# A change to a kernel

A Trainium2 kernel in raw Bass. Each change is traced through the code before it is run; then its result is given, and at the end why.

## The inputs

From the reference program:

~~~python
kernel_name = 'mk_xattn_ffn_d1_seqx_r4_7ee2a3'
~~~

The reference program's inputs, by name, type and shape:

~~~text
x: float32 [8, 512, 256]
ctx_1024: float32 [8, 64, 256]
mask_Bx1xSxS2_ik1: int32 [8, 1, 512, 64]
L0_xattn_WQ: float32 [256, 256]
L0_xattn_bQ: float32 [256]
L0_xattn_WK: float32 [256, 256]
L0_xattn_bK: float32 [256]
L0_xattn_WV: float32 [256, 256]
L0_xattn_bV: float32 [256]
L0_xattn_WO: float32 [256, 256]
L0_xattn_bO: float32 [256]
L0_ffn_gate_w: float32 [2, 256]
L0_ffn_w1: float32 [2, 256, 1024]
L0_ffn_b1: float32 [2, 1024]
L0_ffn_w2: float32 [2, 1024, 256]
L0_ffn_b2: float32 [2, 256]
L0_ffn_sw1: float32 [256, 1024]
L0_ffn_sb1: float32 [1024]
L0_ffn_sw2: float32 [1024, 256]
L0_ffn_sb2: float32 [256]
~~~

## The kernel

This version passes the check below. Parts that the changes do not touch are left out, as marked.

~~~python
import concourse.bass as bass
from concourse import mybir
# ... lines 3 to 8 stand in the diff
AX = mybir.AxisListType
P = 128
def attention_and_routed_ffn(nc, x, ctx, mask, WQ, bQ, WK, bK, WV, bV, WO, bO,
                             gate_w, w1, b1, w2, b2, sw1, sb1, sw2, sb2, out):
    B, S, C = x.shape
    KEYS = ctx.shape[1]
    H, D = 16, 16
    E, HID = w1.shape[0], w1.shape[3]
    KC = C // P
    TB = S // P
    NT = B * TB
    HC = HID // P
# ... lines 21 to 23 left out
    ROW = C + 1
# ... lines 25 to 39 left out
    with es:
        def sb(name, shape, dt=F32):
            return es.enter_context(nc.sbuf_tensor(name, shape, dt))
        def sem(name):
            return es.enter_context(nc.semaphore(name))
        X = sb("X", [P, NT, C])
# ... lines 46 to 52 left out
        xh = sb("xh", [P, TB, C])
        xT = sb("xT", [P, KC, S])
# ... lines 55 to 57 left out
        Zn = sb("Zn", [P, TB, C])
        ZT = xT
        row = sb("row", [P, TB, ROW])
        stage1 = sb("stage1", [P, KC, HID])
        stage2 = sb("stage2", [P, HC, C])
        a1h = sb("a1h", [P, KC, HID], F32R)
        a1l = sb("a1l", [P, KC, HID], F32R)
        a2h = sb("a2h", [P, HC, C], F32R)
        a2l = sb("a2l", [P, HC, C], F32R)
        x2h = sb("x2h", [P, KC, S], F32R)
        x2l = sb("x2l", [P, KC, S], F32R)
        hf = sb("hf", [P, 2, S])
        hh = sb("hh", [P, HC, S], F32R)
        hl = sb("hl", [P, HC, S], F32R)
# ... lines 72 to 81 left out
        gw_b = sb("gw_b", [P, E, C])
        crow = sb("crow", [P, E, C])
        crow_cur = sb("crow_cur", [P, C])
        bq_c = sb("bq_c", [P, KC])
        bk_c = sb("bk_c", [P, KC])
        b1_c = sb("b1_c", [P, E, HC])
# ... lines 88 to 95 stand in the diff
        tok_f = sb("tok_f", [P, NT])
        tok_r = sb("tok_r", [P, NT])
        tile_i = sb("tile_i", [P, ROUTED], I32)
        tile_f = sb("tile_f", [P, ROUTED])
# ... lines 100 to 103 left out
        stA, stB = sb("stA", [P, TB, 6]), sb("stB", [P, TB, 6])
        mvA, mvB = sb("mvA", [P, TB, 2]), sb("mvB", [P, TB, 2])
        rsA, rsB = sb("rsA", [P, TB]), sb("rsB", [P, TB])
        rv, rt = sb("rv", [P, TB]), sb("rt", [P, TB])
# ... lines 108 to 115 stand in the diff
        ids = sb("ids", [P, TB], I32)
        ps = es.enter_context(nc.psum_tensor("ps", [P, 8, 512], F32))
        U = [ps[:, 0, :], ps[:, 1, :]]
        Sb = ps[:, 2:4, :]
        A = [ps[:, 4, :], ps[:, 5, :]]
# ... lines 121 to 128 stand in the diff
            t_ctx t_k t_v t_const t_T1 t_q t_s t_PT t_z t_ZT t_wo t_rank t_T2 t_up t_down""".split()
        s = {n: sem(n) for n in names}
        def halves(bank):
            return bank.rearrange("p (j c) -> p j c", c=C)
        rbc = [hf[:, :, :].rearrange("p a n -> p (a n)").rearrange("p (c m) -> p c m", m=P),
               row[:, :, :].rearrange("p a n -> p (a n)")[:, 0:HC * P].rearrange("p (c m) -> p c m", m=P)]
        w2e = X[:, NT // 2:NT, :].rearrange("p (e j) c -> p e j c", e=E)
        block = es.enter_context(nc.Block())
        @block.sync
        def _(sp):
# ... lines 139 to 144 left out
            sp.dma_start(w2e, w2.rearrange("e p j c -> p e j c")).then_inc(s["d_w2e"], 16)
# ... lines 146 to 152 left out
            sp.wait_ge(s["p_fill"], 2)
            sp.dma_start(sorted_rows.rearrange("(p r) c -> p r c", p=P),
                         fill[:, :].unsqueeze(1).broadcast_to([P, SLOTS // P, ROW])).then_inc(s["d_fill"], 16)
            sp.wait_ge(s["t_const"], 2)
# ... lines 157 to 163 left out
            def routed_in(t):
                e = sp.value_load(exp_i[0:1, bass.ds(t, 1)], min_val=0, max_val=E - 1)
# ... lines 166 to 169 left out
                sp.wait_ge(s["p_ids"], t + 1)
# ... lines 171 to 174 left out
                sp.wait_ge(s["p_rgc"], t + 1)
                sp.dma_start(crow_cur[:], crow[:, bass.ds(e, 1), :].rearrange("p e c -> p (e c)")).then_inc(s["d_crow"], 16)
            with sp.Fori(0, B - 1) as b:
# ... lines 178 to 182 left out
            with sp.Fori(1, ROUTED) as t:
# ... lines 184 to 187 left out
        def _(pool):
            g = nc.gpsimd
            g.memset(ones[:], 1.0).then_inc(s["p_ident"], 1)
            g.memset(dmask[:], 1.0).then_inc(s["p_ident"], 1)
            pool.wait_ge(s["p_ident"], 2)
            g.affine_select(out=ident[:], in_=ones[:], compare_op=ALU.is_equal, fill=0.0, base=0,
                            pattern=[[-1, P]], channel_multiplier=1).then_inc(s["p_ident"], 1)
            g.affine_select(out=tri[:], in_=ones[:], compare_op=ALU.is_gt, fill=0.0, base=0,
                            pattern=[[1, P]], channel_multiplier=-1).then_inc(s["p_ident"], 1)
            pool.wait_ge(s["p_ident"], 4)
            for r in range(2):
                g.affine_select(out=dmask[64 * r:64 * r + 64, :], in_=dmask[64 * r:64 * r + 64, :], compare_op=ALU.is_ge,
                                fill=0.0, base=0, pattern=[[-D, 4]], channel_multiplier=1).then_inc(s["p_dmask"], 1)
            pool.wait_ge(s["p_dmask"], 2)
            for r in range(2):
                g.affine_select(out=dmask[64 * r:64 * r + 64, :], in_=dmask[64 * r:64 * r + 64, :], compare_op=ALU.is_ge,
                                fill=0.0, base=D - 1, pattern=[[D, 4]], channel_multiplier=-1).then_inc(s["p_dmask"], 1)
            pool.wait_ge(s["p_dmask"], 4)
            g.memset(vblk[:], 0.0).then_inc(s["p_vz"], 1)
            pool.wait_ge(s["p_vz"], 1)
            vv = vblk[:, :, :].rearrange("p b (r w) -> p b r w", w=ZW)
            g.memset(vv[0:KEYS, :, :, D:D + 1], 1.0).then_inc(s["p_vz"], 1)
            g.memset(vv[KEYS:P, :, :, ZW - 1:ZW], 1.0).then_inc(s["p_vz"], 1)
            pool.wait_ge(s["p_vz"], 3)
            pool.wait_ge(s["d_mask"], 16)
            g.tensor_scalar(cap[:], cap[:, :, :].bitcast(I32), 0.0, -2e30, ALU.is_equal, ALU.mult).then_inc(s["p_cap0"], 1)
            pool.wait_ge(s["p_cap0"], 1)
            g.tensor_scalar(cap[:], cap[:], 1e30, MASKED, ALU.add, ALU.max).then_inc(s["p_cap"], 1)
            g.iota(tok_i[:], pattern=[[S, B], [1, TB]], base=0, channel_multiplier=TB).then_inc(s["p_tabs"], 1)
            g.iota(ord_i[:], pattern=[[P, NT]], base=0, channel_multiplier=1).then_inc(s["p_tabs"], 1)
            g.iota(tile_i[:], pattern=[[S, ROUTED]], base=0, channel_multiplier=0).then_inc(s["p_tabs"], 1)
            g.memset(sel[:], 0.0).then_inc(s["p_sel0"], 1)
            g.memset(R[:], 0.0).then_inc(s["p_sel0"], 1)
            g.memset(fill[:, 0:C], 0.0).then_inc(s["p_fill"], 1)
            g.memset(fill[:, C:ROW].bitcast(I32), NOBODY).then_inc(s["p_fill"], 1)
            def keys_of(b):
                pool.wait_ge(s["v_kT"], 2)
                pool.wait_ge(s["p_dmask"], 4)
                pool.wait_ge(s["v_vb"], 16)
                pool.wait_ge(s["p_vz"], 3)
                pool.wait_ge(s["d_x"], b * 16 + 16)
                pool.wait_ge(s["d_vec"], 7 * 16)
                pool.wait_ge(s["v_xh"], b + 1)
                g.tensor_tensor(X[:, bass.ds(b * TB, TB), :], X[:, bass.ds(b * TB, TB), :],
                                bo_b[:, :].unsqueeze(1).broadcast_to([P, TB, C]), ALU.add).then_inc(s["p_xb"], 1)
            def keys_build(b, first):
# ... lines 234 to 236 left out
                g.tensor_tensor(kblk[:], kT[:, :, bass.ds(b * KEYS, KEYS)].unsqueeze(2).broadcast_to([P, KC, 4, KEYS]),
                                dmask[:, :].unsqueeze(1).unsqueeze(3).broadcast_to([P, KC, 4, KEYS]),
                                ALU.mult).then_inc(s["p_kb"], 1)
                g.tensor_copy(vcur[:], vblk[:, bass.ds(b, 1), :].rearrange("p b w -> p (b w)")).then_inc(s["p_kb"], 1)
            def subtract_max(b, i):
                pool.wait_ge(s["v_max"], b * 4 + i + 1)
# ... lines 243 to 251 stand in the diff
                pool.wait_ge(s["d_fill"], 16)
                pool.wait_ge(s["p_rowid"], f + 1)
                pool.wait_ge(s["v_slot"], f + 1)
                for j in range(TB):
                    g.indirect_dma_start(out=sorted_rows, out_offset=bass.IndirectOffsetOnAxis(ap=slot_i[:, j:j + 1], axis=0),
                                         in_=row[:, j, :], in_offset=None).then_inc(s["d_scat"], 16)
                pool.wait_ge(s["d_scat"], f * 64 + 64)
            def attention(b, first):
# ... lines 260 to 281 stand in the diff
            pool.wait_ge(s["p_vz"], 3)
            attention(0, True)
# ... lines 284 to 291 stand in the diff
            g.memset(rg[:, 2:4, :], 0.0).then_inc(s["p_rgc"], 1)
            pool.wait_ge(s["p_ids"], 1)
            with pool.Fori(0, ROUTED) as t:
                pool.compute_val(t * 16 + 16)
                pool.wait_ge(s["d_xg"], 16)
                pool.wait_ge(s["d_xg"], t * 16 + 16)
                g.tensor_copy(ids[:], xg[:, :, C].bitcast(I32)).then_inc(s["p_ids"], 1)
                pool.compute_val(t + 2)
                pool.wait_ge(s["d_res"], 16 * B)
                pool.wait_ge(s["p_ids"], t + 2)
                for j in range(TB):
                    g.indirect_dma_start(out=rg[:, j, :], out_offset=None, in_=resid,
                                         in_offset=bass.IndirectOffsetOnAxis(ap=ids[:, j:j + 1], axis=0),
                                         bounds_check=N - 1, oob_is_err=False).then_inc(s["d_rg"], 16)
# ... lines 306 to 313 stand in the diff
                    pool.wait_ge(s["v_y"], t * 4 + (4 * B + j + 1))
                    g.indirect_dma_start(out=outf, out_offset=bass.IndirectOffsetOnAxis(ap=ids[:, j:j + 1], axis=0),
                                         in_=rg[:, j, :], in_offset=None,
                                         bounds_check=N - 1, oob_is_err=False).then_inc(s["d_out"], 16)
                pool.wait_ge(s["d_out"], t * 64 + 64)
        @block.scalar
        def _(act):
# ... lines 321 to 326 left out
            act.dma_start(gw_b[:], gate_w.partition_broadcast(P)).then_inc(s["d_vec"], 16)
            act.dma_start(crow[:], b2.partition_broadcast(P)).then_inc(s["d_vec"], 16)
            act.dma_start(crow_cur[:], sb2.partition_broadcast(P)).then_inc(s["d_vec"], 16)
            act.dma_start(b1_cur[:], sb1).then_inc(s["d_b1"], 16)
# ... lines 331 to 337 stand in the diff
                    a.activation(qT[:, m, :], A[m], ACT.Identity, bias=bq_c[:, m:m + 1]).then_inc(s["a_qT"], 1)
            def expo(b, i):
                act.wait_ge(s["p_sub"], b * 4 + i + 1)
                a.activation(SC[:, i % 2, :], SC[:, i % 2, :], ACT.Exp).then_inc(s["a_exp"], 1)
            def probs_T(b, i):
                for hlf in range(2):
                    act.wait_ge(s["t_PT"], b * 8 + 2 * i + hlf + 1)
                    if i > 0 and hlf == 0:
                        act.wait_ge(s["t_z"], b * 4 + i)
                    a.activation(PT[:, 4 * hlf:4 * hlf + 4, :].rearrange("p a n -> p (a n)"), A[hlf], ACT.Copy).then_inc(s["a_PT"], 1)
            def z_T(b):
                for k in range(KC):
                    act.wait_ge(s["t_ZT"], b * 2 + k + 1)
                    a.activation(ZT[:, k, :], A[k], ACT.Copy).then_inc(s["a_ZT"], 1)
            def ffn_in_high(f):
                for k in range(KC):
                    act.wait_ge(s["t_T2"], f * 2 + k + 1)
                    a.activation(x2h[:, k, :], A[k], ACT.Copy).then_inc(s["a_x2h"], 1)
# ... lines 356 to 403 stand in the diff
            act.wait_ge(s["d_stage1"], 32)
            a.activation(a1h[:], stage1[:], ACT.Copy).then_inc(s["a_w1h"], 1)
            def routed(t, last):
                f = t + B
                ffn_in_high(f)
                act.wait_ge(s["d_b1"], t * 16 + 32)
                for c in range(HC):
                    hidden(f, c)
                    if c == 2:
                        act.wait_ge(s["d_stage2"], t * 16 + 32)
                        act.wait_ge(s["t_down"], f * 4)
                        a.activation(a2h[:], stage2[:], ACT.Copy).then_inc(s["a_w2h"], 1)
                if not last:
                    act.wait_ge(s["d_stage1"], t * 16 + 48)
                    a.activation(a1h[:], stage1[:], ACT.Copy).then_inc(s["a_w1h"], 1)
            with act.Fori(0, ROUTED - 1) as t:
# ... lines 420 to 422 left out
        def _(dve):
            v = nc.vector
            def inverse_root(b, mv, rs, done):
                v.tensor_scalar(rv[:], mv[:, :, 1], EPS, None, ALU.add).then_inc(done, 1)
                dve.wait_ge(done, b * RSTEPS + 1)
                v.tensor_scalar(rs[:, :].bitcast(I32), rv[:, :].bitcast(I32), -0.5, float(0x5F3759DF),
                                ALU.mult, ALU.add).then_inc(done, 1)
                dve.wait_ge(done, b * RSTEPS + 2)
                for k in range(NEWTON):
                    v.tensor_tensor(rt[:], rs[:], rs[:], ALU.mult).then_inc(done, 1)
                    dve.wait_ge(done, b * RSTEPS + 3 * k + 3)
                    v.scalar_tensor_tensor(out=rt[:], in0=rt[:], scalar=-0.5, in1=rv[:], op0=ALU.mult, op1=ALU.mult).then_inc(done, 1)
                    dve.wait_ge(done, b * RSTEPS + 3 * k + 4)
                    v.scalar_tensor_tensor(out=rs[:], in0=rt[:], scalar=1.5, in1=rs[:], op0=ALU.add, op1=ALU.mult).then_inc(done, 1)
                    dve.wait_ge(done, b * RSTEPS + 3 * k + 5)
            def norm1(b):
# ... lines 439 to 442 left out
                last.then_inc(s["v_st1"], 1)
                dve.compute_val(b + 1)
                dve.wait_ge(s["v_st1"], 1)
                dve.wait_ge(s["v_st1"], b + 1)
                for i in range(TB):
                    last = v.bn_aggr(mvA[:, i, :], stA[:, i, :])
                last.then_inc(s["v_mv1"], 1)
                dve.wait_ge(s["v_mv1"], b + 1)
                inverse_root(b, mvA, rsA, s["v_rs1"])
                if not isinstance(b, int) or b > 0:
                    dve.wait_ge(s["t_T1"], b * 2)
                for i in range(TB):
                    last = v.tensor_scalar(xh[:, i, :], X[:, bass.ds(b * TB + i, 1), :].rearrange("p a c -> p (a c)"),
                                           mvA[:, i, 0:1], rsA[:, i:i + 1], ALU.subtract, ALU.mult)
                last.then_inc(s["v_xh"], 1)
            def masked_max(b, i, first):
                dve.wait_ge(s["t_s"], b * 4 + i + 1)
                if i >= 2:
                    dve.wait_ge(s["t_PT"], b * 8 + 2 * i - 2)
                elif not first:
                    dve.wait_ge(s["t_PT"], b * 8 - 4 + 2 * i)
                sc = SC[:, i % 2, :].rearrange("p (h k) -> p h k", k=KEYS)
                v.tensor_tensor(sc, Sb.rearrange("p s (h k) -> p (s h) k", k=KEYS),
                                cap[:, bass.ds(b * TB + i, 1), :].broadcast_to([P, H, KEYS]), ALU.min).then_inc(s["v_min"], 1)
                dve.wait_ge(s["v_min"], b * 4 + i + 1)
                v.tensor_reduce(mx[:, i % 2, :], sc, AX.X, ALU.max).then_inc(s["v_max"], 1)
            def normalise(b, i):
                dve.wait_ge(s["t_z"], b * 4 + i + 1)
                z = Zb[i % 2][:, 0:H * (D + 1)].rearrange("p (h w) -> p h w", w=D + 1)
                v.reciprocal(rec[:, i % 2, :], z[:, :, D]).then_inc(s["v_rec"], 1)
                dve.wait_ge(s["v_rec"], b * 4 + i + 1)
                v.tensor_tensor(Zn[:, i, :].rearrange("p (h d) -> p h d", d=D), z[:, :, 0:D],
                                rec[:, i % 2, :].unsqueeze(2).broadcast_to([P, H, D]), ALU.mult).then_inc(s["v_zn"], 1)
            def attended(b):
                dve.wait_ge(s["p_xb"], b + 1)
                for h in range(2):
                    dve.wait_ge(s["t_wo"], b * 2 + h + 1)
                    xs = X[:, bass.ds(b * TB + 2 * h, 2), :]
                    v.tensor_tensor(xs, halves(A[h]), xs, ALU.add).then_inc(s["v_x1"], 1)
            def norm2(b, first):
                dve.wait_ge(s["v_x1"], 2)
                dve.wait_ge(s["v_x1"], b * 2 + 2)
# ... lines 485 to 494 left out
                inverse_root(b, mvB, rsB, s["v_rs2"])
                if not first:
                    dve.wait_ge(s["d_scat"], b * 64)
                    dve.wait_ge(s["t_T2"], b * 2)
# ... lines 499 to 515 stand in the diff
                r = Zb[1][:, 0:TB]
                v.scalar_tensor_tensor(out=slotA[:], in0=r, scalar=-1.0, in1=tok_f[:, bass.ds(f * TB, TB)],
                                       op0=ALU.mult, op1=ALU.add).then_inc(s["v_sa"], 1)
                v.tensor_tensor(slotB[:], sel[:, 0:TB], tok_r[:, bass.ds(f * TB, TB)], ALU.mult).then_inc(s["v_sb"], 1)
                v.tensor_reduce(rsum[:], sel[:, 0:TB], AX.X, ALU.add).then_inc(s["v_rsum"], 1)
                dve.wait_ge(s["v_sa"], f + 1)
# ... lines 522 to 535 stand in the diff
                v.tensor_tensor(xs, U[d % 2][:, 0:C], xs, ALU.add).then_inc(s["v_y"], 1)
            def split_low(w):
                if w == 1:
                    v.tensor_tensor(a1l[:], stage1[:], a1h[:, :, :].bitcast(F32), ALU.subtract).then_inc(s["v_w1l"], 1)
                else:
                    v.tensor_tensor(a2l[:], stage2[:], a2h[:, :, :].bitcast(F32), ALU.subtract).then_inc(s["v_w2l"], 1)
# ... lines 542 to 579 stand in the diff
                for d in range(2):
                    last = v.tensor_copy(ctxT2[:, k, :, d, :], src)
                last.then_inc(s["v_ctxT"], 1)
            norm1(0)
            dve.wait_ge(s["d_vec"], 8 * 16)
            for m in range(KC):
                dve.wait_ge(s["t_k"], m + 1)
                v.tensor_scalar(kT[:, m, :], Zb[m], bk_c[:, m:m + 1], 0.25, ALU.add, ALU.mult).then_inc(s["v_kT"], 1)
            dve.wait_ge(s["p_vz"], 3)
            vb = vblk[:, :, :].rearrange("p b (r o w) -> p b r o w", o=2, w=D + 1)
            vbank = [U[0], U[1], Sb[:, 0, :], Sb[:, 1, :]]
            for b in range(B):
# ... lines 592 to 594 left out
                for o in range(2):
                    q = slice(64 * o, 64 * o + 64)
                    v.tensor_tensor(vb[q, b, :, o, 0:D], src[q, :, o, :], bias[q, :, o, :], ALU.add).then_inc(s["v_vb"], 1)
            v.tensor_scalar(rb1[:], b1_c[:], 0.0, None, ALU.max).then_inc(s["v_rb1"], 1)
            dve.wait_ge(s["p_tabs"], 3)
            v.tensor_copy(tok_f[:], ord_i[:]).then_inc(s["v_tok"], 1)
            v.tensor_copy(tile_f[:], tile_i[:])
            dve.wait_ge(s["v_tok"], 1)
            v.tensor_scalar(tok_r[:], tok_f[:], -1.0, float(SLOTS - 1), ALU.mult, ALU.add).then_inc(s["v_tokr"], 1)
            v.tensor_tensor(crow_cur[:], crow_cur[:], crow[:, 0, :], ALU.add).then_inc(s["v_cvec"], 1)
            dve.wait_ge(s["v_cvec"], 1)
            v.tensor_tensor(crow_cur[:], crow_cur[:], crow[:, 1, :], ALU.add).then_inc(s["v_cvec"], 1)
            dve.wait_ge(s["v_cvec"], 2)
            dve.wait_ge(s["v_tokr"], 1)
            dve.wait_ge(s["p_cap"], 1)
            dve.wait_ge(s["p_sel0"], 2)
            attention(0, True, False)
            for e in range(E):
                dve.wait_ge(s["t_const"], e + 1)
                v.tensor_tensor(crow[:, 1 - e, :], U[e][:, 0:C], crow_cur[:], ALU.add).then_inc(s["v_crow"], 1)
            dve.wait_ge(s["a_w1h"], 1)
            split_low(1)
            dve.wait_ge(s["a_w2h"], 1)
            split_low(2)
# ... lines 619 to 633 stand in the diff
            for d in range(TB):
                shared_out(B - 1, d)
# ... lines 636 to 642 stand in the diff
                if not last:
                    dve.wait_ge(s["a_w1h"], t + 3)
                    split_low(1)
                    ffn_in_low(f + 1)
                dve.wait_ge(s["p_rgc"], t + 2)
                for d in range(TB):
                    dve.wait_ge(s["t_down"], f * 4 + d + 1)
                    v.tensor_tensor(rg[:, d, :], U[d % 2][:, 0:C], rg[:, d, :], ALU.add).then_inc(s["v_y"], 1)
            with dve.Fori(0, ROUTED - 1) as t:
                routed(t, False)
            routed(ROUTED - 1, True)
# ... lines 654 to 666 stand in the diff
                    pe.wait_ge(s["a_xT"], b * 2 + 2)
                    for k in range(KC):
                        last = T.matmul(A[m], wq[:, k, P * m:P * m + P], xT[:, k, :], start=(k == 0), stop=(k == KC - 1))
                    last.then_inc(s["t_q"], 1)
            def scores(b, i, first):
                if i == 0:
                    pe.wait_ge(s["a_qT"], b * 2 + 2)
                    pe.wait_ge(s["p_kb"], b * 2 + 2)
                    if not first:
                        pe.wait_ge(s["v_min"], b * 4)
                else:
                    pe.wait_ge(s["v_min"], b * 4 + i)
                for k in range(KC):
                    for st in range(2):
                        q = slice(64 * st, 64 * st + 64)
                        last = T.matmul(Sb[:, st, C * k:C * k + C], qT[q, k, P * i:P * i + P],
                                        kblk[q, k, :, :].rearrange("p j n -> p (j n)"), start=True, stop=True)
                last.then_inc(s["t_s"], 1)
            def probs_T(b, i, first):
                pe.wait_ge(s["a_exp"], b * 4 + i + 1)
                if i > 0:
                    pe.wait_ge(s["a_PT"], b * 8 + 2 * i)
                elif not first:
                    pe.wait_ge(s["v_x2l"], b * 2)
                for hlf in range(2):
                    for j in range(4):
                        q = 4 * hlf + j
                        last = T.transpose(A[hlf][:, P * j:P * j + P], SC[:, i % 2, P * q:P * q + P], ident[:])
                    last.then_inc(s["t_PT"], 1)
            def values(b, i, first):
                pe.wait_ge(s["a_PT"], b * 8 + 2 * i + 2)
                if i >= 2:
                    pe.wait_ge(s["v_zn"], b * 4 + i - 1)
                elif not first:
                    pe.wait_ge(s["v_zn"], b * 4 - 1 + i)
                    pe.wait_ge(s["v_slot"], b)
                for st in range(2):
                    for k in range(KC):
                        for jj in range(2):
                            q = (st * 2 + k) * 2 + jj
                            r = 4 * k + 2 * st + jj
                            last = T.matmul(Zb[i % 2][:, ZW * r:ZW * r + ZW], PT[:, q, :], vcur[:, ZW * r:ZW * r + ZW],
                                            start=True, stop=True)
                last.then_inc(s["t_z"], 1)
            def z_T(b):
                pe.wait_ge(s["v_zn"], b * 4 + 4)
                pe.wait_ge(s["a_PT"], b * 8 + 8)
                for k in range(KC):
                    for i in range(TB):
                        last = T.transpose(A[k][:, P * i:P * i + P], Zn[:, i, P * k:P * k + P], ident[:])
                    last.then_inc(s["t_ZT"], 1)
            def project_out(b):
                pe.wait_ge(s["a_ZT"], b * 2 + 2)
                for h in range(2):
                    for j in range(2):
                        i = 2 * h + j
                        for k in range(KC):
                            last = T.matmul(A[h][:, C * j:C * j + C], ZT[:, k, P * i:P * i + P], wo[:, k, :],
                                            start=(k == 0), stop=(k == KC - 1))
                    last.then_inc(s["t_wo"], 1)
            def rank(f):
                pe.wait_ge(s["v_sel"], f + 1)
# ... lines 729 to 736 stand in the diff
            def ffn_in_T(f, src):
                for k in range(KC):
                    for i in range(TB):
                        last = T.transpose(A[k][:, P * i:P * i + P], src[:, i, P * k:P * k + P], ident[:])
                    last.then_inc(s["t_T2"], 1)
            def shared_in_T(f):
                pe.wait_ge(s["v_row"], f * 4 + 4)
                pe.wait_ge(s["a_qT"], f * 2 + 4)
                ffn_in_T(f, row)
            def up(f, c, routed=False):
                if c == 0:
                    pe.wait_ge(s["v_x2l"], f * 2 + 2)
                if c < 2 and routed:
                    pe.wait_ge(s["v_y"], f * 4 - 1 + c)
                if c >= 2:
                    pe.wait_ge(s["a_hf"], f * 8 + c - 1)
                n = 0
                for k in range(KC):
                    for w, xx in ((a1h, x2h), (a1h, x2l), (a1l, x2h)):
                        last = T.matmul(U[c % 2], w[:, k, P * c:P * c + P], xx[:, k, :], start=(n == 0), stop=(n == 3 * KC - 1))
                        n += 1
# ... lines 758 to 764 stand in the diff
                    pe.wait_ge(s["v_y"], f * 4 + d - 1)
                n = 0
                for c in range(HC):
                    for hid, w in ((hh, a2h), (hh, a2l), (hl, a2h)):
# ... lines 769 to 823 stand in the diff
            pe.wait_ge(s["d_ctx"], 16)
            for k in range(KC):
                for j in range(TB):
                    last = T.transpose(A[k][:, P * j:P * j + P], ctx_nat[:, j, P * k:P * k + P], ident[:])
                last.then_inc(s["t_ctx"], 1)
            pe.wait_ge(s["d_wk"], 16)
            for m in range(KC):
                pe.wait_ge(s["v_ctxT"], 2)
                for k in range(KC):
                    last = T.matmul(Zb[m].rearrange("p (b n) -> p b n", n=KEYS), wk[:, k, P * m:P * m + P], ctxT2[:, k, :, 0, :],
# ... lines 834 to 836 left out
            vbank = [U[0], U[1], Sb[:, 0, :], Sb[:, 1, :]]
            for b in range(B):
                for k in range(KC):
                    last = T.matmul(vbank[b // 2][:, (b % 2) * C:(b % 2) * C + C], ctxT2[:, k, b, :, :].rearrange("p d n -> p (d n)"),
                                    wv[:, k, :], start=(k == 0), stop=(k == KC - 1))
                if b % 2 == 1:
# ... lines 843 to 859 stand in the diff
            pe.wait_ge(s["v_x2l"], f * 2 + 2)
            ffn_in_T(B, xg)
            for d in range(TB):
                down(f, d)
            def routed(t, last):
                f = t + B
                pe.wait_ge(s["v_w1l"], t + 2)
                for c in range(HC):
                    up(f, c, True)
                if not last:
                    pe.wait_ge(s["d_xg"], t * 16 + 32)
                    pe.wait_ge(s["v_x2l"], f * 2 + 2)
                    ffn_in_T(f + 1, xg)
                pe.wait_ge(s["v_w2l"], t + 2)
                for d in range(TB):
                    down(f, d)
            with pe.Fori(0, ROUTED - 1) as t:
# ... lines 877 to 882 left out
def _laid_out(name, a):
# ... lines 884 to 888 left out
    if short in ("bQ", "bK", "sb1"):
        return a.reshape(-1, P).T
# ... lines 891 to 911 left out
~~~

## The check

Each version is built for the chip and then run in the instruction-level simulator with its race detector on. The run must end, and the outputs must be finite and agree with the reference within bounds. A version can fail by a data race, a semaphore race, a deadlock, NaN or inf, wrong values, a read of memory that it has not written, or a refusal by the build. The simulator fills memory that was never written with NaN and refuses most reads of bytes that still belong to an earlier tile.

## Change 1, to the kernel above

~~~diff
--- before.py
+++ after.py
@@ -3,6 +3,7 @@
 from contextlib import ExitStack
 F32 = mybir.dt.float32
 F32R = mybir.dt.float32r
+BF16 = mybir.dt.bfloat16
 I32 = mybir.dt.int32
 ALU = mybir.AluOpType
 ACT = mybir.ActivationFunctionType
@@ -88,8 +89,8 @@
         b1_cur = sb("b1_cur", [P, HC])
         rb1 = sb("rb1", [P, E, HC])
         ident = sb("ident", [P, P])
-        tri = sb("tri", [P, P])
-        ones = sb("ones", [P, P])
+        tri = sb("tri", [P, P], BF16)
+        ones = sb("ones", [P, P], BF16)
         dmask = sb("dmask", [P, 4])
         tok_i = sb("tok_i", [P, NT], I32)
         ord_i = sb("ord_i", [P, NT], I32)
@@ -108,8 +109,8 @@
         mx = sb("mx", [P, 2, H])
         rec = sb("rec", [P, 2, H])
         gsc = sb("gsc", [P, TB, E])
-        sel = sb("sel", [P, TB + 1])
-        R = sb("R", [P, 1])
+        sel = sb("sel", [P, TB + 1], BF16)
+        R = sb("R", [P, TB + 1], BF16)
         rsum = sb("rsum", [P, 1])
         slotA, slotB = sb("slotA", [P, TB]), sb("slotB", [P, TB])
         slot_i = sb("slot_i", [P, TB], I32)
@@ -121,8 +122,8 @@
         Zb = [ps[:, 6, :], ps[:, 7, :]]
         names = """d_x d_ctx d_wk d_wv d_wq d_wo d_mask d_vec d_w2e d_stage1 d_stage2 d_b1 d_fill d_res
             d_scat d_xg d_rg d_crow d_out
-            p_ident p_dmask p_tabs p_cap0 p_cap p_fill p_vz p_kb p_xb p_sub p_rowid p_hl p_ids p_rgc p_sel0
-            v_ctxT v_kT v_vb v_tok v_tokr v_cvec v_rb1 v_crow0 v_crow v_st1 v_mv1 v_rs1 v_xh v_min v_max v_x2l v_hh
+            p_ident p_dmask p_tabs p_cap0 p_cap p_fill p_vz p_kb p_xb p_sub p_rowid p_ids p_rgc p_sel0
+            v_ctxT v_kT v_vb v_tok v_tokr v_cvec v_rb1 v_crow0 v_crow v_st1 v_mv1 v_rs1 v_xh v_min v_max v_x2l v_hh v_hl
             v_rec v_zn v_y v_x1 v_st2 v_mv2 v_rs2 v_row v_gate v_sel v_sa v_sb v_slot v_rsum v_R v_n0 v_exp
             v_expi v_w1l v_w2l v_rbx
             a_rbc a_xT a_qT a_exp a_PT a_ZT a_x2h a_hf a_w1h a_w2h
@@ -243,9 +244,6 @@
                 sc = SC[:, i % 2, :].rearrange("p (h k) -> p h k", k=KEYS)
                 g.tensor_tensor(sc, sc, mx[:, i % 2, :].unsqueeze(2).broadcast_to([P, H, KEYS]),
                                 ALU.subtract).then_inc(s["p_sub"], 1)
-            def hidden_low(f, c):
-                pool.wait_ge(s["v_hh"], f * 8 + c + 1)
-                g.tensor_tensor(hl[:, c, :], hf[:, c % 2, :], hh[:, c, :].bitcast(F32), ALU.subtract).then_inc(s["p_hl"], 1)
             def scatter(f):
                 pool.wait_ge(s["v_row"], f * 4 + 4)
                 g.tensor_copy(row[:, :, C].bitcast(I32), tok_i[:, bass.ds(f * TB, TB)]).then_inc(s["p_rowid"], 1)
@@ -260,22 +258,11 @@
                 keys_build(b, first)
                 keys_of(b)
                 subtract_max(b, 0)
+                subtract_max(b, 1)
                 if not first:
                     scatter(b - 1)
-                    hidden_low(b - 1, 0)
-                    hidden_low(b - 1, 1)
-                subtract_max(b, 1)
-                if not first:
-                    hidden_low(b - 1, 2)
-                    hidden_low(b - 1, 3)
-                    hidden_low(b - 1, 4)
                 subtract_max(b, 2)
-                if not first:
-                    hidden_low(b - 1, 5)
-                    hidden_low(b - 1, 6)
                 subtract_max(b, 3)
-                if not first:
-                    hidden_low(b - 1, 7)
             pool.wait_ge(s["v_kT"], 2)
             pool.wait_ge(s["p_dmask"], 4)
             pool.wait_ge(s["v_vb"], 16)
@@ -284,8 +271,6 @@
             with pool.Fori(1, B) as b:
                 attention(b, False)
             scatter(B - 1)
-            for c in range(HC):
-                hidden_low(B - 1, c)
             pool.wait_ge(s["t_ctx"], 2)
             pool.wait_ge(s["t_v"], 4)
             g.memset(rg[:, 0:2, :], 0.0).then_inc(s["p_ids"], 1)
@@ -306,8 +291,6 @@
                 pool.wait_ge(s["d_rg"], t * 64 + 64)
                 pool.wait_ge(s["d_crow"], t * 16 + 16)
                 g.tensor_tensor(rg, rg, crow_cur[:, :].unsqueeze(1).broadcast_to([P, TB, C]), ALU.add).then_inc(s["p_rgc"], 1)
-                for c in range(HC):
-                    hidden_low(t + B, c)
                 for j in range(TB):
                     pool.compute_val(t * 4 + (4 * B + j + 1))
                     pool.wait_ge(s["v_y"], 4 * B)
@@ -331,7 +314,8 @@
             def queries_T(b):
                 for k in range(KC):
                     act.wait_ge(s["t_T1"], b * 2 + k + 1)
-                    a.activation(xT[:, k, :], A[k], ACT.Copy).then_inc(s["a_xT"], 1)
+                    act.wait_ge(s["t_wo"], b * 2)
+                    a.activation(xT[:, k, :], Sb[:, k, :], ACT.Copy).then_inc(s["a_xT"], 1)
             def project_q(b):
                 for m in range(KC):
                     act.wait_ge(s["t_q"], b * 2 + m + 1)
@@ -356,48 +340,52 @@
             def hidden(f, c):
                 act.wait_ge(s["t_up"], f * 8 + c + 1)
                 if c >= 2:
-                    act.wait_ge(s["p_hl"], f * 8 + c - 1)
+                    act.wait_ge(s["v_hl"], f * 8 + c - 1)
                 a.activation(hf[:, c % 2, :], U[c % 2], ACT.Relu, bias=b1_cur[:, c:c + 1]).then_inc(s["a_hf"], 1)
-            def attention(b, first):
-                queries_T(b)
+            def attention(b, first, last):
                 project_q(b)
                 if not first:
-                    ffn_in_high(b - 1)
+                    f = b - 1
+                    ffn_in_high(f)
+                    hidden(f, 0)
                 expo(b, 0)
                 if not first:
-                    hidden(b - 1, 0)
-                    hidden(b - 1, 1)
-                    hidden(b - 1, 2)
+                    hidden(f, 1)
+                    hidden(f, 2)
+                probs_T(b, 0)
                 expo(b, 1)
                 if not first:
-                    hidden(b - 1, 3)
-                probs_T(b, 0)
-                if not first:
-                    hidden(b - 1, 4)
+                    hidden(f, 3)
+                    hidden(f, 4)
                 expo(b, 2)
-                if not first:
-                    hidden(b - 1, 5)
                 probs_T(b, 1)
                 if not first:
-                    hidden(b - 1, 6)
-                    hidden(b - 1, 7)
+                    hidden(f, 5)
+                probs_T(b, 2)
                 expo(b, 3)
-                probs_T(b, 2)
+                if not first:
+                    hidden(f, 6)
+                    hidden(f, 7)
                 probs_T(b, 3)
                 z_T(b)
+                if not last:
+                    queries_T(b + 1)
             act.wait_ge(s["d_vec"], 8 * 16)
             act.wait_ge(s["v_rb1"], 1)
             for e in range(E):
                 a.activation(rbc[e], rb1[:, e, :].unsqueeze(2).broadcast_to([P, HC, P]), ACT.Copy).then_inc(s["a_rbc"], 1)
-            attention_first = True
-            attention(0, attention_first)
+            for k in range(KC):
+                act.wait_ge(s["t_T1"], k + 1)
+                a.activation(xT[:, k, :], Sb[:, k, :], ACT.Copy).then_inc(s["a_xT"], 1)
+            attention(0, True, False)
             act.wait_ge(s["d_stage1"], 16)
             a.activation(a1h[:], stage1[:], ACT.Copy).then_inc(s["a_w1h"], 1)
             act.wait_ge(s["d_stage2"], 16)
             a.activation(a2h[:], stage2[:], ACT.Copy).then_inc(s["a_w2h"], 1)
             act.wait_ge(s["d_b1"], 16)
-            with act.Fori(1, B) as b:
-                attention(b, False)
+            with act.Fori(1, B - 1) as b:
+                attention(b, False, False)
+            attention(B - 1, False, True)
             ffn_in_high(B - 1)
             for c in range(HC):
                 hidden(B - 1, c)
@@ -499,17 +487,15 @@
                 for i in range(TB):
                     v.tensor_scalar(row[:, i, 0:C], X[:, bass.ds(b * TB + i, 1), :].rearrange("p a c -> p (a c)"),
                                     mvB[:, i, 0:1], rsB[:, i:i + 1], ALU.subtract, ALU.mult).then_inc(s["v_row"], 1)
-            def gate(b, first):
+            def gate(b, e):
                 dve.wait_ge(s["v_row"], b * 4 + 4)
-                for e in range(E):
-                    for i in range(TB):
-                        if e > 0:
-                            dve.wait_ge(s["v_gate"], b * 8 + i + 1)
-                        v.tensor_tensor_reduce(out=Zn[:, i, :], in0=row[:, i, 0:C], in1=gw_b[:, e, :], scale=1.0, scalar=0.0,
-                                               op0=ALU.mult, op1=ALU.add, accum_out=gsc[:, i, e:e + 1]).then_inc(s["v_gate"], 1)
+                for i in range(TB):
+                    if e > 0:
+                        dve.wait_ge(s["v_gate"], b * 8 + i + 1)
+                    v.tensor_tensor_reduce(out=Zn[:, i, :], in0=row[:, i, 0:C], in1=gw_b[:, e, :], scale=1.0, scalar=0.0,
+                                           op0=ALU.mult, op1=ALU.add, accum_out=gsc[:, i, e:e + 1]).then_inc(s["v_gate"], 1)
+            def choose(b):
                 dve.wait_ge(s["v_gate"], b * 8 + 8)
-                if not first:
-                    dve.wait_ge(s["t_rank"], b)
                 v.tensor_tensor(sel[:, 0:TB], gsc[:, :, 1], gsc[:, :, 0], ALU.is_gt).then_inc(s["v_sel"], 1)
             def slots(f):
                 dve.wait_ge(s["t_rank"], f + 1)
@@ -522,14 +508,16 @@
                 dve.wait_ge(s["v_sb"], f + 1)
                 v.tensor_tensor(slot_i[:], slotA[:], slotB[:], ALU.add).then_inc(s["v_slot"], 1)
                 dve.wait_ge(s["v_rsum"], f + 1)
-                v.tensor_tensor(R[:], R[:], rsum[:], ALU.add).then_inc(s["v_R"], 1)
+                v.tensor_tensor(R[:], R[:], rsum[:, :].broadcast_to([P, TB + 1]), ALU.add).then_inc(s["v_R"], 1)
             def ffn_in_low(f):
                 for k in range(KC):
                     dve.wait_ge(s["a_x2h"], f * 2 + k + 1)
                     v.tensor_tensor(x2l[:, k, :], A[k], x2h[:, k, :].bitcast(F32), ALU.subtract).then_inc(s["v_x2l"], 1)
-            def hidden_high(f, c, first=False):
+            def hidden_split(f, c):
                 dve.wait_ge(s["a_hf"], f * 8 + c + 1)
                 v.tensor_copy(hh[:, c, :], hf[:, c % 2, :]).then_inc(s["v_hh"], 1)
+                dve.wait_ge(s["v_hh"], f * 8 + c + 1)
+                v.tensor_tensor(hl[:, c, :], hf[:, c % 2, :], hh[:, c, :].bitcast(F32), ALU.subtract).then_inc(s["v_hl"], 1)
             def shared_out(f, d):
                 dve.wait_ge(s["t_down"], f * 4 + d + 1)
                 xs = X[:, bass.ds(f * TB + d, 1), :].rearrange("p a c -> p (a c)")
@@ -542,38 +530,42 @@
             def attention(b, first, last):
                 masked_max(b, 0, first)
                 if not first:
-                    slots(b - 1)
-                    ffn_in_low(b - 1)
-                    hidden_high(b - 1, 0)
-                    hidden_high(b - 1, 1)
+                    f = b - 1
+                    ffn_in_low(f)
                 masked_max(b, 1, first)
                 if not first:
-                    for c in (2, 3, 4):
-                        hidden_high(b - 1, c)
+                    gate(f, 0)
+                    hidden_split(f, 0)
+                    gate(f, 1)
+                    hidden_split(f, 1)
+                    choose(f)
+                    hidden_split(f, 2)
+                masked_max(b, 2, first)
+                if not first:
+                    slots(f)
                 normalise(b, 0)
-                masked_max(b, 2, first)
-                if not first:
-                    hidden_high(b - 1, 5)
+                if not first:
+                    hidden_split(f, 3)
+                    hidden_split(f, 4)
+                masked_max(b, 3, first)
+                if not first:
+                    hidden_split(f, 5)
                 normalise(b, 1)
-                if not first:
-                    hidden_high(b - 1, 6)
-                masked_max(b, 3, first)
-                if not first:
-                    hidden_high(b - 1, 7)
-                normalise(b, 2)
-                if not first:
-                    shared_out(b - 1, 0)
                 if not last:
                     norm1(b + 1)
+                if not first:
+                    hidden_split(f, 6)
+                    hidden_split(f, 7)
+                normalise(b, 2)
                 normalise(b, 3)
                 if not first:
-                    shared_out(b - 1, 1)
-                    shared_out(b - 1, 2)
+                    shared_out(f, 0)
+                    shared_out(f, 1)
+                    shared_out(f, 2)
                 attended(b)
                 if not first:
-                    shared_out(b - 1, 3)
+                    shared_out(f, 3)
                 norm2(b, first)
-                gate(b, first)
             for k in range(KC):
                 dve.wait_ge(s["t_ctx"], k + 1)
                 src = A[k].rearrange("p (b n) -> p b n", n=KEYS)
@@ -619,15 +611,18 @@
             with dve.Fori(1, B - 1) as b:
                 attention(b, False, False)
             attention(B - 1, False, True)
+            ffn_in_low(B - 1)
+            gate(B - 1, 0)
+            gate(B - 1, 1)
+            choose(B - 1)
             slots(B - 1)
             v.tensor_scalar(n0[:], Zb[1][:, TB:TB + 1], -1.0, float(N), ALU.mult, ALU.add).then_inc(s["v_n0"], 1)
             dve.wait_ge(s["v_n0"], 1)
             v.tensor_scalar(exp_f[:], tile_f[:], n0[:, 0:1], None, ALU.is_ge).then_inc(s["v_exp"], 1)
             dve.wait_ge(s["v_exp"], 1)
             v.tensor_copy(exp_i[:], exp_f[:]).then_inc(s["v_expi"], 1)
-            ffn_in_low(B - 1)
             for c in range(HC):
-                hidden_high(B - 1, c)
+                hidden_split(B - 1, c)
             dve.wait_ge(s["a_w1h"], 2)
             split_low(1)
             ffn_in_low(B)
@@ -636,7 +631,7 @@
             def routed(t, last):
                 f = t + B
                 for c in range(HC):
-                    hidden_high(f, c)
+                    hidden_split(f, c)
                     if c == 2:
                         dve.wait_ge(s["a_w2h"], t + 2)
                         split_low(2)
@@ -654,13 +649,11 @@
         @block.tensor
         def _(pe):
             T = nc.tensor
-            def transposed_queries(b, first):
+            def transposed_queries(b):
                 pe.wait_ge(s["v_xh"], b + 1)
-                if not first:
-                    pe.wait_ge(s["v_x1"], b * 2)
                 for k in range(KC):
                     for i in range(TB):
-                        last = T.transpose(A[k][:, P * i:P * i + P], xh[:, i, P * k:P * k + P], ident[:])
+                        last = T.transpose(Sb[:, k, P * i:P * i + P], xh[:, i, P * k:P * k + P], ident[:])
                     last.then_inc(s["t_T1"], 1)
             def project_q(b):
                 for m in range(KC):
@@ -729,8 +722,7 @@
                 pe.wait_ge(s["v_zn"], f * 4 + 4)
                 o = Zb[1]
                 T.matmul(o[:, 0:TB + 1], tri[:], sel[:], start=True, stop=False)
-                for j in range(TB + 1):
-                    T.matmul(o[:, j:j + 1], ones[:], R[:], start=False, stop=False)
+                T.matmul(o[:, 0:TB + 1], ones[:], R[:], start=False, stop=False)
                 for j in range(1, TB + 1):
                     last = T.matmul(o[:, j:TB + 1], ones[:], sel[:, 0:TB + 1 - j], start=False, stop=(j == TB))
                 last.then_inc(s["t_rank"], 1)
@@ -758,7 +750,7 @@
                 last.then_inc(s["t_up"], 1)
             def down(f, d):
                 if d == 0:
-                    pe.wait_ge(s["p_hl"], f * 8 + 8)
+                    pe.wait_ge(s["v_hl"], f * 8 + 8)
                 if d < 2:
                     pe.wait_ge(s["a_hf"], f * 8 + 7 + d)
                 else:
@@ -769,55 +761,58 @@
                         last = T.matmul(U[d % 2][:, 0:C], hid[:, c, P * d:P * d + P], w[:, c, :], start=(n == 0), stop=(n == 3 * HC - 1))
                         n += 1
                 last.then_inc(s["t_down"], 1)
-            def attention(b, first):
-                transposed_queries(b, first)
+            def attention(b, first, last):
+                if not first:
+                    pe.wait_ge(s["v_x1"], b * 2)
                 project_q(b)
                 scores(b, 0, first)
-                f = b - 1
+                if not first:
+                    f = b - 1
+                    shared_in_T(f)
+                scores(b, 1, first)
+                if not first:
+                    for c in range(3):
+                        up(f, c)
+                probs_T(b, 0, first)
+                scores(b, 2, first)
                 if not first:
                     rank(f)
-                    shared_in_T(f)
-                    up(f, 0)
-                    up(f, 1)
-                scores(b, 1, first)
-                if not first:
-                    up(f, 2)
                     up(f, 3)
-                probs_T(b, 0, first)
+                values(b, 0, first)
                 if not first:
                     up(f, 4)
-                values(b, 0, first)
-                scores(b, 2, first)
+                probs_T(b, 1, first)
+                scores(b, 3, first)
                 if not first:
                     up(f, 5)
-                probs_T(b, 1, first)
+                values(b, 1, first)
+                probs_T(b, 2, first)
                 if not first:
                     up(f, 6)
-                values(b, 1, first)
-                scores(b, 3, first)
-                if not first:
                     up(f, 7)
-                probs_T(b, 2, first)
-                if not first:
-                    down(f, 0)
                 values(b, 2, first)
                 if first:
                     pe.wait_ge(s["d_w2e"], 16)
                     pe.wait_ge(s["a_rbc"], 2)
                     for e in range(E):
                         for c in range(HC):
-                            last = T.matmul(U[e][:, 0:C], rbc[e][:, c, :], w2e[:, e, c, :], start=(c == 0), stop=(c == HC - 1))
-                        last.then_inc(s["t_const"], 1)
+                            last_mm = T.matmul(U[e][:, 0:C], rbc[e][:, c, :], w2e[:, e, c, :], start=(c == 0), stop=(c == HC - 1))
+                        last_mm.then_inc(s["t_const"], 1)
                 probs_T(b, 3, first)
                 if not first:
+                    down(f, 0)
+                values(b, 3, first)
+                if not first:
                     down(f, 1)
-                values(b, 3, first)
                 z_T(b)
                 if not first:
                     down(f, 2)
                 if first:
                     pe.wait_ge(s["d_wo"], 16)
                 project_out(b)
+                if not last:
+                    pe.wait_ge(s["v_min"], b * 4 + 4)
+                    transposed_queries(b + 1)
                 if not first:
                     down(f, 3)
             pe.wait_ge(s["p_ident"], 4)
@@ -843,17 +838,19 @@
                     last.then_inc(s["t_v"], 1)
             pe.wait_ge(s["d_wq"], 16)
             pe.wait_ge(s["v_vb"], 16)
-            attention(0, True)
+            transposed_queries(0)
+            attention(0, True, False)
             pe.wait_ge(s["v_w1l"], 1)
             pe.wait_ge(s["v_w2l"], 1)
             pe.wait_ge(s["v_crow"], 2)
-            with pe.Fori(1, B) as b:
-                attention(b, False)
+            with pe.Fori(1, B - 1) as b:
+                attention(b, False, False)
+            attention(B - 1, False, True)
             f = B - 1
-            rank(f)
             pe.wait_ge(s["v_row"], f * 4 + 4)
             pe.wait_ge(s["v_x1"], f * 2 + 2)
             ffn_in_T(f, row)
+            rank(f)
             for c in range(HC):
                 up(f, c)
             pe.wait_ge(s["d_xg"], 16)
~~~

### Trace

Step 1. Hunks in order.
- BF16 is named. tri and ones become bf16. sel becomes bf16 [P,5]. R becomes bf16 [P,5] instead of fp32 [P,1].
- Semaphore p_hl goes and v_hl comes.
- Pool loses hidden_low everywhere; scatter(b-1) now sits between subtract_max(b,1) and subtract_max(b,2).
- ACT: queries_T reads Sb (banks 2,3) instead of A (banks 4,5), waits t_wo, and moves to the end of the preceding attention. hidden waits v_hl. The block order changes and B-1 is peeled.
- DVE: gate is split by e and moved, with choose, into the next iteration. The t_rank wait is dropped. hidden_split writes hh and hl. R is added to with broadcast rsum. norm1(b+1) moves earlier.
- PE: transposes go to Sb. rank uses one R matmul of 5 columns. down waits v_hl. The order changes; transposed_queries(b+1) follows project_out(b).

Step 2. Are bf16 counts exact? vbank is indexed b//2 over four banks, so B=8, with TB=512/128=4. sel and tri hold 0 or 1. R per partition reaches at most 32, which bf16 holds exactly, and every intermediate integer is too. The PE sums into fp32 PSUM. The old loop wrote ones·R to each of columns 0..4; now R has five equal columns (all memset to 0, all receiving the same rsum), so `T.matmul(o[:, 0:TB + 1], ones[:], R[:], ...)` gives the same numbers. Both operands of each rank matmul are bf16. `slotB` is bf16 times fp32 into fp32, and rsum stays fp32. R's bf16 add is elementwise, not a reduction output. Values hold.

Step 3. Are the operands legal and written? The memsets of ones, sel and R use the new tiles whole; p_sel0 still counts 2. `affine_select(out=ident[:], in_=ones[:]...)` casts bf16 1.0 to fp32, exactly. hl on DVE is two SBUF inputs, all at partition 0, like a1l's subtract, so the Vector quadrant hazard is absent. No new GpSimd access touches PSUM.

Step 4. Does dropping t_rank let choose overwrite sel under rank(f-1)? choose(f) runs in iteration f+1. slots(f-1) ran in iteration f with `dve.wait_ge(s["t_rank"], f + 1)`, here value f. DVE program order then puts the write behind it. For choose(7), slots(6) in attention(7) covers it. R written by slots(f-1) precedes choose(f), whose v_sel rank(f) waits on; the Trainium skill calls the Vector queue strict FIFO. Ordered.

Step 5. Does gate's scratch harm Zn? gate(f,0) writes Zn in attention(b), after masked_max(b,1) and before normalise(b,0). The old Zn was read by z_T(b-1), and attended(b-1) waited t_wo, later on PE. normalise(b,0) follows choose, which waits v_gate 8f+8. gate(f,1) waits 8f+i+1 and gate(f,0) reaches 8f+4. row[:, :, 0:C], which gate reads, is rewritten only in norm2(b), after d_scat 64b and t_T2 2b, and after gate in DVE order. Sound.

Step 6. Sb as transpose target. transposed_queries(b+1) waits v_min 4b+4, so masked_max(b,3) has read both banks. ACT reads bank 2+k after t_T1, while PE may write bank 3: the collision rule is per bank, so no clash. Before scores(b+1,0) rewrites Sb, PE project_q waits a_xT 2(b+1)+2. For b=0, PE waits v_vb 16, so the V banks have been read. xT is ZT: queries_T(b+1) waits t_wo 2(b+1), meaning project_out(b) ended; z_T(b) waits t_ZT, behind project_q(b). Clean.

Step 7. A banks. project_q(b) waits v_x1 2b, so attended(b-1) has read A. shared_in_T(f) waits a_qT 2f+4=2b+2. probs_T(b,0) waits v_x2l 2b, the last read after x2h. The rest chain by a_PT and a_ZT. At the tail, ffn_in_T waits v_x1 16.

Step 8. Zb[1]: rank(f) waits v_zn 4f+4, so normalise(b-1,3) has read it. values(b,0) waits v_slot b and values(b,1) follows it, so slotA has read bank 7. The start=True that clears bits there hits only finished values. At the tail no later PE write shown touches bank 7 before n0.

Step 9. hf, hh, hl and U. hidden(f,2) waits v_hl 8f+1, hidden_split(f,0)'s last read of hf[0]. hidden(f,0) has no wait on the previous hf[0] reader: is it ordered? t_up 8f+1 comes from up(f,0), which waits v_x2l 2f+2, and ffn_in_low(f) follows hidden_split(f-1,7) and shared_out(f-1,3) on DVE. That also covers U for up(f,0) and up(f,1). hl(f) rewrites after a_hf 8f+1, whose up follows down(f-1,3) on PE, which finishes in order. In routed, ffn_in_low(f+1) is after all hidden_split(f,·), so the hf order holds there too.

Step 10. Deadlock, b=1, f=0. PE: project_q, scores 0, shared_in_T; DVE masked_max 0 gives v_min 5, then ffn_in_low needs a_x2h, from ACT after project_q. scores 1, up 0..2: up 2 needs a_hf 1, from hidden(0,0), before expo(1,0). expo 0 needs p_sub 5, given. probs_T 0, scores 2 (v_min 6), rank needs v_sel 1: choose follows hidden_split 1, which needs hidden(0,1), after expo 0. Satisfied. hidden_split 2 needs hidden 2, which needs v_hl 1. Then masked_max 2 needs t_s 7 and t_PT 10, both before rank. slots gets t_rank; values 0 gets v_slot 1. Pool scatter waits v_slot 1, then subtract_max 2 gives expo 2.
hidden 4 needs up 4, after values 0, whose a_PT 10 precedes expo 1 on ACT. probs_T 1 needs a_exp 6; scores 3 needs v_min 7; up 5 needs a_hf 4; values 1 needs a_PT 12, after expo 2. probs_T 2 needs a_exp 7; up 7 needs a_hf 6. masked_max 3 needs t_PT 12. expo 3 precedes hidden 6 and 7; hidden_split 7 precedes down 0. No cycle.

Step 11. End of iteration, first and last. down 2 needs v_y 4f+1: shared_out 0 follows normalise 3, before z_T ends. attended follows shared_out 2; down 3 comes after transposed_queries(b+1), needing v_xh from the earlier norm1. No wait there points forward. With b=0, expo 2 precedes probs_T 1 on ACT: masked_max 2 needs t_PT 2 only. At b=7, `last` skips queries, norm1 and transposes alike on all three engines. Tail: ffn_in_T, then rank needs choose(7), which needs only ffn_in_low and gate; up follows.

Step 12. Pool's removal. p_ids 1 formerly also implied all hidden blocks of B-1. SP waits p_ids in routed_in, but the lines after it (171 to 174, such as the b1 load's own wait) are left out; nothing printed shows them leaning on it. scatter(B-1) with its d_scat wait still precedes p_ids. In routed, v_y still orders Pool behind down.

Step 13. Forecast: a pass. The riskiest access is the reuse of Sb for query transposes, closed by `pe.wait_ge(s["v_min"], b * 4 + 4)` and the a_xT wait. The residual doubt is the unseen SP waits and any reliance on p_ids.

Verdict before the run: it passes the check (chance of passing: 82 in 100).

### Result

The version passed the check.

## Why change 1 passed

A near version deadlocked:

~~~text
DeadlockException: Deadlock detected!
simulate(): machine quiescent with 19 timeline(s) still parked — deadlock:
  core 0 I-104: parked on SemWait { wait: SyncWait { sync_type: semaphore, id: 168, ant_name: Some("v_expi"), wait_mode: sem_ge_imm, wait_value: Some(1), wait_reg: None }, receive_overhead_ns: 0 }
  core 0 I-1639: parked on SemWait { wait: SyncWait { sync_type: semaphore, id: 178, ant_name: Some("a_x2h"), wait_mode: sem_ge_imm, wait_value: Some(15), wait_reg: None }, receive_overhead_ns: 7 }
[cut]
~~~

From that version to this one:

~~~diff
--- before.py
+++ after.py
@@ -848,8 +848,8 @@
             attention(B - 1, False, True)
             f = B - 1
-            rank(f)
             pe.wait_ge(s["v_row"], f * 4 + 4)
             pe.wait_ge(s["v_x1"], f * 2 + 2)
             ffn_in_T(f, row)
+            rank(f)
             for c in range(HC):
                 up(f, c)
~~~

The place most likely to break is the tail after `attention(B - 1, False, True)`. The change moved the last gate and choose out of attention, so on DVE they now stand behind `ffn_in_low(B - 1)`. With f = 7 that call first waits a_x2h 15. ACT gives 15 in `ffn_in_high`, after t_T2 15, and PE gives t_T2 15 in `ffn_in_T(f, row)`. `rank(f)` waits v_sel 8, which only `choose(B - 1)` gives. PE must therefore issue `ffn_in_T(f, row)` before `rank(f)`, and this version does.

The near version has them the other way round. PE stops in rank on v_sel 8, the transposes never issue, ACT has no t_T2 15, and DVE stops in `ffn_in_low` on a_x2h. The message prints exactly that wait, value 15; the v_expi 1 wait is downstream, since DVE raises v_expi after that call. The PE and ACT ends of the cycle are in the cut part, so they are read from the code.

The kernel before the change also had rank first. It was safe there because `gate(b, first)` raised v_sel inside attention. The rule, that each engine runs its stream in order and a wait blocks what follows, comes from the code and the message.

On a chip. No chip run of this version is shown, and a pass in the simulator leaves that open.

The trace in hindsight. The forecast was right. The end of step 11 decided it: "ffn_in_T, then rank needs choose(7)", the order whose reversal deadlocked, though in one line and without the values v_sel 8 and a_x2h 15. Step 13 instead names the Sb reuse as riskiest; its lines do hold.

Step 11 is false in a detail: "masked_max 2 needs t_PT 2 only". At b=0 it also waits t_s 3, which `scores(0, 2)` gives, so nothing changes. Its "before z_T ends" is enforced by no wait; down 2 is ordered by v_y 4f+1.

The other waits recounted in steps 4 to 10 agree with the code. Step 12 rested on the left-out SP lines; the pass settles that doubt for the simulator.

To carry over. When a software-pipelined stage moves to the next iteration, retrace the peeled tail as its own program: follow each engine's first wait there to the engine that raises it, and, where the moved stage itself stands behind that first wait, check that the raising instruction is not queued behind a wait on the moved stage.
